# A change to a kernel

A Trainium2 kernel in raw Bass. Each change is traced through the code before it is run; then its result is given, and at the end why.

## The inputs

The reference program's inputs, by name, type and shape:

~~~text
L0_attn_x: float32 [4, 1024, 128]
L0_attn_Wz0: float32 [128, 128]
L0_attn_bz0: float32 [128]
L0_attn_Wh0: float32 [128, 128]
L0_attn_bh0: float32 [128]
L0_attn_Wz1: float32 [128, 128]
L0_attn_bz1: float32 [128]
L0_attn_Wh1: float32 [128, 128]
L0_attn_bh1: float32 [128]
L0_ffn_slot_init: float32 [64, 128]
L0_ffn_w1: float32 [256, 64]
L0_ffn_b1: float32 [64]
L0_ffn_w2: float32 [64, 64]
L0_ffn_b2: float32 [64]
L0_ffn_tau: float32 [1]
L0_ffn_Wih: float32 [384, 128]
L0_ffn_Whh: float32 [384, 128]
L0_ffn_bih: float32 [384]
L0_ffn_bhh: float32 [384]
L0_ffn_wq: float32 [128, 32]
L0_ffn_bq: float32 [32]
L0_ffn_wk: float32 [128, 32]
L0_ffn_bk: float32 [32]
L0_ffn_wv: float32 [128, 128]
L0_ffn_bv: float32 [128]
L0_ffn_ln_g: float32 [128]
L0_ffn_ln_b: float32 [128]
L0_ffn_wvp: float32 [128, 128]
L0_ffn_bvp: float32 [128]
L0_ffn_wo: float32 [128, 128]
L0_ffn_bo: float32 [128]
L1_attn_Wq: float32 [128, 128]
L1_attn_bq: float32 [128]
L1_attn_Wk: float32 [128, 128]
L1_attn_bk: float32 [128]
L1_attn_Wv: float32 [128, 128]
L1_attn_bv: float32 [128]
L1_attn_Wo: float32 [128, 128]
L1_attn_bo: float32 [128]
L1_attn_sample_idx: int32 [35]
L1_ffn_gate_w: float32 [2, 128]
L1_ffn_w1: float32 [2, 128, 512]
L1_ffn_b1: float32 [2, 512]
L1_ffn_w2: float32 [2, 512, 128]
L1_ffn_b2: float32 [2, 128]
L1_ffn_sw1: float32 [128, 512]
L1_ffn_sb1: float32 [512]
L1_ffn_sw2: float32 [512, 128]
L1_ffn_sb2: float32 [128]
L2_attn_Wq: float32 [128, 1024]
L2_attn_bq: float32 [1024]
L2_attn_Wk: float32 [128, 1024]
L2_attn_bk: float32 [1024]
L2_attn_Wv: float32 [128, 1024]
L2_attn_bv: float32 [1024]
L2_attn_Wo: float32 [1024, 128]
L2_attn_bo: float32 [128]
L2_ffn_router_w: float32 [8, 128]
L2_ffn_w13: float32 [8, 128, 512]
L2_ffn_w2: float32 [8, 256, 128]
L3_attn_norm_w: float32 [128]
L3_attn_skip_w: float32 [256, 128]
L3_attn_in_w: float32 [256, 128]
L3_attn_conv_w: float32 [256, 1, 4]
L3_attn_conv_b: float32 [256]
L3_attn_wd1: float32 [64, 256]
L3_attn_wd2: float32 [256, 64]
L3_attn_wd2_b: float32 [256]
L3_attn_wb: float32 [16, 256]
L3_attn_wc: float32 [16, 256]
L3_attn_A_log: float32 [256, 16]
L3_attn_W_D: float32 [256]
L3_attn_out_w: float32 [128, 256]
L3_ffn_Wr: float32 [128, 8]
L3_ffn_br: float32 [8]
L3_ffn_W1: float32 [8, 128, 512]
L3_ffn_b1: float32 [8, 512]
L3_ffn_W2: float32 [8, 512, 128]
L3_ffn_b2: float32 [8, 128]
~~~

## The kernel

This version passes the check below. Parts that the changes do not touch are left out, as marked.

~~~python
import numpy as np
import concourse.bass as bass
from concourse import mybir
from contextlib import ExitStack
F32 = mybir.dt.float32
FR = mybir.dt.float32r
I32 = mybir.dt.int32
ALU = mybir.AluOpType
ACT = mybir.ActivationFunctionType
AX = mybir.AxisListType.X
FILL = -3.0e38
NB, L, D = 4, 1024, 128
T = NB * L
NT = T // 128
CH = 512
NCH = T // CH
GROUPS = [
# ... lines 18 to 37 left out
LATE = 6
# ... lines 39 to 41 left out
XROWS = 8 * T + 8 * 128
# ... lines 43 to 47 left out
    off, at, spans = 0, {}, []
# ... lines 49 to 73 left out
class Sig:
    def __init__(self, lent, keys):
        self.sem, first = lent
        self.keys, self.n = list(keys), 0
        self.place = {k: first + j + 1 for j, k in enumerate(self.keys)}
        assert len(self.place) == len(self.keys), "an event twice"
        lent[1] += len(self.keys)
    def __call__(self, key):
        assert self.keys[self.n] == key, (self.keys[self.n], key)
        self.n += 1
        return self.sem, 1
    def at(self, key):
        return self.sem, self.place[key]
# ... lines 87 to 89 left out
    def wait_ge(self, sem, n):
        if n > self.passed.get(id(sem), 0):
            self.eng.wait_ge(sem, n)
            self.passed[id(sem)] = n
class Arena:
    def __init__(self, mem, memr, size, at=0):
        self.mem, self.memr, self.size, self.o = mem, memr, size, at
    def __call__(self, cols, rows=128, dt=F32):
# ... lines 98 to 105 left out
def ch(ap, i, k=CH):
    return ap[:, i * k:(i + 1) * k]
def tile(ap, i):
    return ap[:, i * 128:(i + 1) * 128]
# ... lines 110 to 116 left out
def build(nc, wp, xT_d, sidx_d, cs_d, vecs_d, dc_d, pad_d, out_d):
    at, spans, WN = place()
    ctx = ExitStack()
    lone = lambda n: ctx.enter_context(nc.semaphore(n))
    sem = Semaphores(lone)
    s_w = [lone(f"s_w{i}") for i in range(len(GROUPS))]
# ... lines 123 to 127 left out
    rows_d = nc.dram_tensor("rows", (NCH, 32, CH), F32).ap()
# ... lines 129 to 135 left out
    sorted_d = nc.dram_tensor("sorted", (XROWS, 144), F32).ap()
    result_d = nc.dram_tensor("results", (YROWS, 128), F32).ap()
# ... lines 138 to 147 left out
    W = mem["W"]
    XT, XK, SM = mem["XT"][:, :], mem["XK"][:, :], mem["SM"][:, :]
    PSALL = nc.alloc_psum_tensor("ps", [128, 4096], F32)[:, :]
    PS = [PSALL[:, i * 512:(i + 1) * 512] for i in range(8)]
    def w(name):
        r, o, c = at[name]
        return W[0:r, o:o + c]
# ... lines 155 to 157 left out
    def mm(out, lhsT, rhs, start=True, stop=True, **k):
        return nc.tensor.matmul(out, lhsT, rhs, start=start, stop=stop, **k)
# ... lines 160 to 163 left out
    turn = lambda out, x, ident: nc.tensor.transpose(out, x, ident)
    def keep_busy(bank, n):
        for _ in range(n):
            mm(bank, w("ident"), w("WihT")[:, 0:128].unsqueeze(1).to_broadcast([128, 4, 128]))
    def act(out, x, f, bias=0.0, scale=1.0, acc=None):
        if acc is None:
            return nc.scalar.activation(out, x, f, bias=bias, scale=scale)
        return nc.scalar.activation(out, x, f, bias=bias, scale=scale, accum_out=acc)
    acopy = lambda o, a: nc.scalar.copy(o, a)
    copy = lambda o, a: nc.vector.tensor_copy(o, a)
    tt = lambda o, a, b, op: nc.vector.tensor_tensor(o, a, b, op)
    ts = lambda o, a, s1, s2, op0, op1=None: (nc.vector.tensor_scalar(o, a, s1, s2, op0, op1) if op1 is not None
                                             else nc.vector.tensor_scalar(o, a, s1, None, op0))
    stt = lambda o, a, s, b, op0, op1: nc.vector.scalar_tensor_tensor(out=o, in0=a, scalar=s, in1=b, op0=op0, op1=op1)
    gtt = lambda o, a, b, op: nc.gpsimd.tensor_tensor(o, a, b, op)
# ... lines 179 to 228 left out
    def layernorm(k):
        ar = arena()
        junk = [ar(512) for _ in range(2)]
        ss, rs, sd = SM[:, 0:32], SM[:, 32:64], SM[:, 480:512]
        src, plan = XT, ln_plans[k]
        pc, pt = PS[0:4], PS[4:7]
        q4 = lambda ap, i: ap[:, 4 * i:4 * i + 4]
        joined = k == 1
# ... lines 237 to 254 left out
                        r = turn(tile(pt[i % 3], j), tile(XK, 4 * i + j), w("ident"))
# ... lines 256 to 298 left out
    def stage1():
        ar = arena()
# ... lines 301 to 306 left out
        bias = Sig(sem("s1_biases"), ("nb", "bh5"))
        zh = Sig(sem("s1_projected"), seq)
        up, sg = (Sig(sem("s1_" + n), seq) for n in ("update_gate", "gates"))
# ... lines 310 to 312 left out
        before = lambda p, n: seq[p - n]
# ... lines 314 to 379 left out
    def stage2():
        ar = arena()
# ... lines 382 to 399 left out
        ident = w("ident")
        ph = [PS[0], PS[1], PS[5], PS[6]]
        pl = [PS[j][:, 0:256] for j in (2, 3, 7, 0, 1, 2, 3, 7)]
        po = [PS[6], PS[7], PS[2], PS[3]]
# ... lines 404 to 410 left out
        hid, gelu = Sig(sem("s2_hidden"), range(NCH)), Sig(sem("s2_gelu"), range(NCH))
# ... lines 412 to 418 left out
        def pe(e):
# ... lines 420 to 424 left out
            def hidden(i):
                if i >= 4:
                    e.wait_ge(*gelu.at(i - 4))
                mm(ph[i % 4][0:64, :], w1[:, 0:64], ch(XT, i)).then_inc(*hid(i))
            def logits(i):
# ... lines 430 to 655 left out
    def stage3():
        ar = arena()
        NU = 560
        hm, hmT, ident, ones = w("hm"), w("hmT"), w("ident"), w("ones")
# ... lines 660 to 672 left out
        ar.o = mark
# ... lines 674 to 706 left out
        def ahead(args, name):
            made = 0
            for k in range(len(args)):
                out = []
                while made < min(k + 3, len(args)):
                    out.append((name, args[made]))
                    made += 1
                yield out
# ... lines 715 to 725 left out
        def put(b):
            yield [("pos", (b, 0)), ("pos", (b, 1))]
            hots = ahead([(b, i, j) for i in range(2) for j in range(5)], "uhot")
            for i in range(2):
                out = []
                for j in range(5):
                    out += next(hots) + [("put", (b, i, j))]
                    if j % 2:
                        yield out
                        out = []
                yield out + [("placed", (b, i))]
                yield [("oproj", (b, i))]
# ... lines 738 to 740 left out
        plan_b1, plan_b2, plan = [], [], []
        kv0 = keys_values(0)
        for _ in range(4):
# ... lines 744 to 771 left out
        units = ("score", "ptile", "attend")
# ... lines 773 to 801 left out
        bank = lambda s, a: PS[5 + bank3[s, a][0]]
        def bank_free(e, s, a):
            before = bank3[s, a][1]
            if before is not None:
                e.wait_ge(*let_go[before[0]].at(before[1]))
# ... lines 807 to 1116 left out
            nc.vector.tensor_tensor_scan(one64, one64, MT, 0.0, ALU.mult, ALU.add).then_inc(*V("scan"))
# ... lines 1118 to 1146 left out
    def stage4():
        ar, ax = arena(), arena_xk()
        ar.o = 1024 + 2 * 3072
        b2 = SM[:, 92:93]
        Gg, Gh, Gl = ar(128), ar(128, dt=FR), ar(128, dt=FR)
        units = (8, 9, 10, 11, 0, 1, 2, 3, 4, 5, 6, 7)
# ... lines 1153 to 1163 left out
        plan, second, pend = [("x", 0), ("choose", 0)], [], []
# ... lines 1165 to 1181 left out
        nth = {a: j for j, a in enumerate(order)}
        back = lambda a, n: order[nth[a] - n]
        wsum = Sig(sem("s4_sums"), ("gate", "gate high", "gate low", "b2a", "b2", "nb a", "nb"))
        x_high, x_low = Sig(sem("s4_x_high"), range(NCH)), Sig(sem("s4_x_low"), range(NCH))
# ... lines 1186 to 1188 left out
        up_pe = Sig(sem("s4_up"), order)
        high, low = Sig(sem("s4_high"), order), Sig(sem("s4_low"), order)
        q_act = Sig(sem("s4_high_unbiased"), order)
        dn_pe, y_dve = Sig(sem("s4_down"), order), Sig(sem("s4_added"), range(NCH))
# ... lines 1193 to 1333 left out
        act(q4(d_sd, i), q4(d_ss, i), ACT.Sqrt, bias=eps).then_inc(*dev(i))
# ... lines 1335 to 1342 left out
            r = turn(tile(bank, j), rows_of(i)[:, j, 0:128], w("ident"))
# ... lines 1344 to 1365 left out
    def gates_dve(e, i, part, bank=None):
# ... lines 1367 to 1379 left out
            nc.vector.tensor_reduce(q4(d_sm, i), p, AX, ALU.add).then_inc(*sig("sum"))
# ... lines 1381 to 1425 left out
        nc.vector.tensor_reduce(t, s3, AX, ALU.add).then_inc(*sig("both"))
# ... lines 1427 to 1440 left out
    def stage5():
        ar = Arena(mem["TMP"], mem["TMPr"], TN - DCN)
        CS, bvr = ar(1024), ar(1024)
        sets = [tuple(ar(n) for n in (2048, 2048, 1024, 2048, 1040)) for _ in range(2)]
        AM = [ar(512) for _ in range(4)]
# ... lines 1446 to 1449 left out
        co, ident = w("coss"), w("ident")
# ... lines 1451 to 1491 left out
        plan = [("weights", 0), ("x", (0, 0)), ("x", (0, 1))]
# ... lines 1493 to 1541 left out
        bank = lambda s, a: PS[bank2[s, a][0]]
# ... lines 1543 to 1560 left out
        def bank_free(e, s, a):
            before = bank2[s, a][1]
            if before is None:
                return
            s, (m, j) = before
            if s == "key":
                e.wait_ge(*k_act.at((m, j)))
            elif s == "value":
                e.wait_ge(*v_act.at((m, j)))
            elif j == 0:
                e.wait_ge(*q_act.at((m, 1)))
            else:
                e.wait_ge(*q_dve.at((m, 3)))
# ... lines 1574 to 1576 left out
        def pe(e):
            for step, a in plan:
                if step in ("key", "query", "value"):
# ... lines 1580 to 1585 left out
                    wt = lambda o: (wh[:, o:o + 128], wl[:, o:o + 128])
# ... lines 1587 to 1623 left out
                elif step == "out":
# ... lines 1625 to 1627 left out
                    am, po = a4(AM[a % 4]), PS[5 + a % 2]
# ... lines 1629 to 1820 left out
    def stage6():
        ar, ax = Arena(mem["TMP"], mem["TMPr"], TN - DCN), arena_xk()
# ... lines 1823 to 1842 left out
        ident = w("ident")
        NG, NP = NTL // 4, NTL // 2
        bank = {("back", a): PS[0], ("route", a): PS[1], ("centre", b): PS[2], ("back", b): PS[3], ("rank", a): PS[4],
                ("route", b): PS[5], ("rank", b): PS[6]}
        plan = [("split", 0), ("split", 1), ("back", a), ("route", a), ("centre", b), ("gates", a), ("norm", b), ("back", b), ("rank", a),
                ("route", b), ("gates", b), ("rank", b), ("tiles", 0)] + [("split", j) for j in range(2, 12)]
# ... lines 1849 to 1868 left out
        ph, pf, py = PS[1:4], PS[4:6], PS[6:8]
# ... lines 1870 to 1989 left out
            nc.vector.tensor_reduce(ej, g3(GE, NTL), AX, ALU.add).then_inc(*sig("rows"))
# ... lines 1991 to 1994 left out
        def dve(e):
# ... lines 1996 to 2014 left out
            for step, a in walk:
                if step == "turn_x":
                    p = pick.rearrange("p (n v x) -> p n v x", n=4, v=2)
                    rows = xg3[:, 4 * (a % 2):4 * (a % 2) + 4, 128:144].rearrange("p n (v x) -> p n v x", v=2)
# ... lines 2019 to 2046 left out
            def join(i):
# ... lines 2048 to 2069 left out
        def sync(e):
# ... lines 2071 to 2074 left out
            for j in range(NTL):
                if j % 8 == 0:
                    nc.sync.reg_load(regs, trow[0:1, j:j + 8])
                    rows = [nc.sync.snap(r, min_val=0, max_val=XROWS - 128) for r in regs]
# ... lines 2079 to 2081 left out
                nc.sync.dma_start(xg3[:, j % 8, :], sorted_d[bass.ds(rows[j % 8], 128), :]).then_inc(s_rows_in[j % 8], 16)
            weights(LATE).then_inc(s_w[LATE], 16)
            for q in range(NP - YR, NP):
                e.wait_ge(*puts(q))
            back = result_d[0:2 * T, :].rearrange("(h n p) d -> p h n d", h=2, p=128)
            for i in range(NCH):
                if i >= 3:
                    e.wait_ge(*zt.at(i - 3))
                for h in range(2):
                    nc.sync.dma_start(h4(YB[i % 3])[:, h], back[:, h, 4 * i:4 * i + 4, :]).then_inc(s_back[i % 3], 16)
        return dict(pe=pe, dve=dve, act=scalar, pool=pool, sync=sync)
# ... lines 2093 to 2099 stand in the diff
        ar, ax = Arena(mem["TMP"], mem["TMPr"], TN), arena_xk()
        high_at = at["w13"][1] + 1024
        homes = [(arena_w(spans[LATE][1], spans[3][1]), 3), (arena_w(high_at + 4096, spans[4][1]), 2),
                 (arena_w(at["Wz0"][1], spans[0][1]), 1), (arena_w(at["iotau"][1], spans[7][1]), 1)]
        W1h, W1l = mem["Wr"][:, high_at:high_at + 4096], mem["Wr"][:, at["W1"][1]:at["W1"][1] + 4096]
        W1, W2 = w("W1"), w("W2")
# ... lines 2106 to 2108 left out
        more = lambda n: [(spare.pop() if spare else ar)(512) for _ in range(n)]
        Bb, Cr, Ub, Hb, Cb = (more(n) for n in (4, 4, 6, 4, 6))
        narrow = ar(512)
        d1, Bw = narrow[0:64, :], [narrow[64 + 32 * j:96 + 32 * j, :] for j in range(2)]
# ... lines 2113 to 2121 stand in the diff
        Ab, ups, po, Yp, misc = (PS[0], PS[3]), (PS[1], PS[4]), PS[2], PS[5:7], PS[7]
        skT = w("skT")
        by_pool = lambda g: g % 16 % 3 == 1
        table = gates_d[0]
        NORM = {6: ("centre", "square", "root", "norm", "back", "rows", "back2", "rows2"),
                7: ("centre", "square", "root", "norm", "back", "rows", "logits", "logits_out"),
                8: ("centre", "square", "root", "norm", "store")}
        norm = lambda n, i: [(s, (n, i)) for s in NORM[n]]
# ... lines 2130 to 2244 stand in the diff
        s_aexp = Sig(sem("s7_decay_exp"), ("A",))
        sk_pe, sk_act, cv_pe, xt_act, ev_act, gt_dve = (
            Sig(sem("s7_" + n), oe) for n in ("skip_pe", "skip_tanh", "conv_pe", "x_tanh", "x_half", "skip_gate"))
        xs_dve = Sig(sem("s7_x"), of(plan, "shut"))
        I = range(NCH)
        rk_pe, rk_act, bc_pe, ex_act, ln_act, dl_dve, dx_pool, out_pe, res_dve = (
            Sig(sem("s7_" + n), I) for n in ("rank_pe", "rank", "bc_pe", "delta_exp", "delta_log", "delta", "dx", "out_pe", "out"))
        de_pe, mx_act, ab_act = (Sig(sem("s7_delta_" + n), of(plan, "delta")) for n in ("pe", "max", "abs"))
        zg_dve = Sig(sem("s7_y_gated"), [(i, e) for i in I for e in range(2)])
        G = range(GN)
        GE = [(g, e) for g in G for e in range(2)]
        raw_act = Sig(sem("s7_b_rows"), I)
        a_act, u_pool, h_dve, y_pe = (Sig(sem("s7_" + n), GE) for n in ("decay", "input", "state", "y_sum"))
        hc_dve, hc_pool = (Sig(sem("s7_read_" + n), [(g, e) for g, e in GE if by_pool(g) == p]) for n, p in (("dve", False), ("pool", True)))
        read = lambda g, x: (hc_pool if by_pool(g) else hc_dve).at((g, x))
        c_act = Sig(sem("s7_carried"), [(g, e) for g, e in GE if g // 16 % 2 == 0])
        n_cen, n_sq = (Sig(sem("s7_norm_" + n), of(plan, p)) for n, p in (("centred", "centre"), ("squares", "square")))
        n_x = Sig(sem("s7_normed"), [a for a in of(plan, "norm") if a[0] < 8])
        n_last = Sig(sem("last_normed"), I)
        own_copy = lambda a: a[0] != 6 or a[1] >= 2
        n_cp = Sig(sem("s7_norm_copied"), [a for a in of(plan, "square") if own_copy(a)])
        n_va, n_rt, n_tr = (Sig(sem("s7_norm_" + n), of(plan, p)) for n, p in (("variance", "root"), ("root", "root"), ("turned", "back")))
        n_xa, n_tr2, n_xk = (Sig(sem("s7_norm_" + n), of(plan, p)) for n, p in (("rows", "rows"), ("turned2", "back2"), ("rows2", "rows2")))
        n_lg, n_lgs = (Sig(sem("s7_norm_" + n), of(plan, "logits")) for n in ("logits", "logits_kept"))
        taps = Sig(sem("s7_taps"), ("taps",))
        names_r = "logits max shifted sum reciprocal probs top cum below always kept_probs fill kept_or_fill replaced taken kept".split()
        filled = Sig(sem("moe_filled"), ("fill",))
        mr = Sig(sem("moe_route"), [(i, n) for i in I for n in names_r])
# ... lines 2273 to 2289 stand in the diff
        bank_no = lambda s, a: first_bank.get((s, a), 7)
        before, holder = {}, {}
        for t in takers:
# ... lines 2293 to 2299 stand in the diff
            if last is None:
                return
            if last[0] == "centre":
                e.wait_ge(*(n_cp if own_copy(last[1]) else n_x).at(last[1]))
            else:
                e.wait_ge(*let_go[last[0]].at(last[1]))
        scratch = {6: SA, 7: SA, 8: SC}
        def pe(e):
            e.wait_ge(s_w[5], 16)
            for step, a in plan:
                if step == "centre":
                    n, i = a
                    bank_free(e, step, a)
# ... lines 2313 to 2319 stand in the diff
                elif step == "back":
                    n, i = a
                    bank_free(e, step, a)
                    e.wait_ge(*n_x.at(a))
                    for j in range(4):
                        r = turn(tile(bank(step, a), j), tile(SA, j), w("ident"))
                    r.then_inc(*n_tr(a))
                elif step == "logits":
                    i = a[1]
                    bank_free(e, step, a)
                    e.wait_ge(*n_xa.at(a))
                    e.wait_ge(s_w[LATE], 16)
                    for j in range(4):
                        r = mm(misc[:, 8 * j:8 * j + 8], tile(XT, 4 * i + j), w("Wr"))
                    r.then_inc(*n_lg(a))
                elif step == "back2":
                    n, i = a
                    bank_free(e, step, a)
                    for j in range(4):
                        r = turn(tile(bank(step, a), j), tile(SB, j), w("ident"))
                    r.then_inc(*n_tr2(a))
                elif step == "open":
                    i, x = a
# ... lines 2343 to 2360 stand in the diff
                    for x in range(2):
                        r = mm(bank(step, a)[0:64, :], w("wd1T")[:, x * 64:(x + 1) * 64], ch(sets[a % 2][1], x), x == 0, x == 1)
                    r.then_inc(*rk_pe(a))
                elif step == "bc":
                    bank_free(e, step, a)
# ... lines 2366 to 2368 left out
                elif step == "delta":
                    i, x = a
                    bank_free(e, step, a)
                    e.wait_ge(*rk_act.at(i))
                    mm(bank(step, a), tile(w("wd2T"), x), d1).then_inc(*de_pe(a))
                elif step == "tail":
                    g, x = a
                    i, n = divmod(g, 16)
                    e.wait_ge(*read(g, x))
# ... lines 2378 to 2385 left out
                    mm(Yp[x], w("ident"), Cb[(2 * g + x) % 6], False, n == 15).then_inc(*y_pe(a))
                elif step == "out":
                    bank_free(e, step, a)
                    e.wait_ge(*zg_dve.at((a, 1)))
# ... lines 2390 to 2408 stand in the diff
                    for j in range(4):
                        r = turn(tile(misc[0:8, :], j), wk[:, 8 * j:8 * j + 8], w("ident"))
                    r.then_inc(*rw_pe(a))
                elif step == "up":
# ... lines 2413 to 2435 stand in the diff
                e.wait_ge(*h_dve.at((g, x)))
                acopy(car[:, j:j + 1], Hb[(2 * g + x) % 4][:, 511:512]).then_inc(*c_act((g, x)))
        def scalar(e):
            e.wait_ge(s_w[5], 16)
            act(negA, w("Alog"), ACT.Exp).then_inc(*s_aexp("A"))
            e.wait_ge(*const.at("A"))
            for step, a in plan:
                if step == "square":
                    n, i = a
                    x = bank("centre", a)
                    e.wait_ge(*n_cen.at(a))
                    if own_copy(a):
                        if n == 8 and i:
                            e.wait_ge(s_out, 16 * i)
                        acopy(scratch[n], x).then_inc(*n_cp(a))
# ... lines 2451 to 2496 left out
                elif step == "softplus":
# ... lines 2498 to 2503 left out
                    act(ch(ev, x), bank("delta", a), ACT.Abs, bias=w("wd2b")[:, x:x + 1]).then_inc(*ab_act(a))
                elif step == "exp":
                    e.wait_ge(*ab_act.at((a, 1)))
                    act(ev, ev, ACT.Exp, scale=-1.0).then_inc(*ex_act(a))
                elif step == "log":
                    e.wait_ge(*ex_act.at(a))
                    act(ev, ev, ACT.Ln, bias=1.0).then_inc(*ln_act(a))
                elif step == "bc_out":
# ... lines 2512 to 2514 left out
                    acopy(Bw[a % 2], bank("bc", a)[0:32, :]).then_inc(*raw_act(a))
                elif step == "decay":
                    g, x = a
                    i, n = divmod(g, 16)
# ... lines 2519 to 2521 left out
                        e.wait_ge(*h_dve.at((g - 1, x)))
                    act(Ab[x], ch(sets[i % 2][2], x), ACT.Exp, scale=negA[:, x * 16 + n:x * 16 + n + 1]).then_inc(*a_act(a))
# ... lines 2524 to 2532 stand in the diff
                        e.wait_ge(*up_pe.at((a - 2, 7, 3)))
                    acopy(xparts[a % 2][0], ch(XT, a)).then_inc(*x_high(a))
                elif step == "shift":
                    e.wait_ge(*mr.at((a, "shifted")))
                    act(lg, lg, ACT.Exp).then_inc(*mr_exp(a))
                elif step == "row_out":
# ... lines 2539 to 2545 stand in the diff
            l3 = g3(lg, 4)
            e.wait_ge(*n_lgs.at((7, i)))
            tt(l3, l3, w("brr").unsqueeze(1).to_broadcast([128, 4, 8]), ALU.add).then_inc(*sig("logits"))
            done("logits")
# ... lines 2550 to 2552 left out
        def probs(e, i):
# ... lines 2554 to 2556 left out
            nc.vector.tensor_reduce(l_s, l3, AX, ALU.add).then_inc(*sig("sum"))
            done("sum")
# ... lines 2559 to 2561 left out
            tt(p3, l3, spread(l_s, 8), ALU.mult).then_inc(*sig("probs"))
        def route(e, i, r):
# ... lines 2564 to 2595 left out
        def dve(e):
# ... lines 2597 to 2600 left out
                last = ts(tile(WDd, x), w("ident"), w("WD")[:, x:x + 1], None, ALU.mult)
# ... lines 2602 to 2607 left out
            for step, a in plan:
# ... lines 2609 to 2623 left out
                elif step == "scan":
# ... lines 2625 to 2634 left out
                    if g >= 2:
                        e.wait_ge(*read(g - 2, x))
                    nc.vector.tensor_tensor_scan(Hb[q % 4], Ab[x], Ub[q % 6], first, ALU.mult, ALU.add).then_inc(*h_dve(a))
                elif step == "read" and not by_pool(a[0]):
# ... lines 2639 to 2645 left out
                elif step == "output":
                    i, x = a
                    sk, xs, dl, dx = sets[i % 2]
# ... lines 2649 to 2652 left out
                    stt(z, Yp[x], 0.5, ch(sk, x), ALU.mult, ALU.mult).then_inc(*zg_dve(a))
                elif step == "result":
                    x = ch(XT, a)
# ... lines 2656 to 2687 stand in the diff
                    tt(g3(SC, 4), g3(SC, 4), spread(root(i)[:, 0:4], 128), ALU.mult).then_inc(*n_last(i))
        def pool(e):
            e.wait_ge(s_eps, 2)
            for step, a in plan:
                if step == "root":
# ... lines 2693 to 2699 left out
                    gtt(r, r, power if n == 6 else power[:, 0:4], ALU.pow).then_inc(*n_rt(a))
                elif step == "dx":
                    sk, xs, dl, dx = sets[a % 2]
                    e.wait_ge(*dl_dve.at(a))
                    gtt(dx, dl, xs, ALU.mult).then_inc(*dx_pool(a))
                elif step == "head":
                    i, n = divmod(a, 16)
                    dx = sets[i % 2][3]
                    e.wait_ge(s_row_in[a % 4], 16 * (a // 4 + 1))
                    e.wait_ge(*dx_pool.at(i))
                    for x in range(2):
# ... lines 2711 to 2713 left out
                        gtt(Ub[q % 6], ch(dx, x), Bb[a % 4], ALU.mult).then_inc(*u_pool((a, x)))
                elif step == "read" and by_pool(a[0]):
# ... lines 2716 to 2721 left out
                    gtt(Cb[q % 6], Cr[g % 4], Hb[q % 4], ALU.mult).then_inc(*hc_pool(a))
                elif step == "weights":
                    e.wait_ge(*w_high.at(a))
                    gtt(ch(W1l, a), ch(W1, a), ch(W1h, a).bitcast(F32), ALU.subtract).then_inc(*w_low(a))
                elif step == "split":
# ... lines 2727 to 2732 stand in the diff
            for step, a in plan:
                if step == "head":
                    i, n = divmod(a, 16)
# ... lines 2736 to 2742 left out
                    if a >= 4:
                        e.wait_ge(*read(a - 4, 1))
                    nc.sync.dma_start(Cr[a % 4], rows_d[i, 16 + n:17 + n, :].partition_broadcast(128)).then_inc(s_row_in[4 + a % 4], 16)
                elif step == "row_out":
                    e.wait_ge(*rw_act.at(a))
                    nc.sync.dma_start(table[:, 512 * a:512 * a + 512], RW).then_inc(s_gst[a % 2], 16)
                elif step == "fetch":
# ... lines 2750 to 2757 stand in the diff
                    e.wait_ge(*n_last.at(i))
                    nc.sync.dma_start(out_d.rearrange("b (n p) d -> p (b n) d", p=128)[:, 4 * i:4 * i + 4, :], g3(SC, 4)).then_inc(s_out, 16)
# ... lines 2760 to 2766 left out
    weights = lambda g: nc.sync.dma_start(W[:, spans[g][0]:spans[g][1]], wp[:, src[g]:src[g] + spans[g][1] - spans[g][0]])
# ... lines 2768 to 2803 left out
    def _(engine):
# ... lines 2805 to 2810 left out
        for x in range(8):
            rows = sorted_d[x * T:(x + 1) * T, :].rearrange("(n p) d -> n p d", p=128)
            nc.sync.dma_start(rows, pad_d.unsqueeze(0).to_broadcast([T // 128, 128, 144])).then_inc(s_pad, 16)
        rows = sorted_d[8 * T:XROWS, :].rearrange("(n p) d -> n p d", p=128)
# ... lines 2815 to 2847 left out
    before = (p[:, None] < p[None, :]) * 1.0
# ... lines 2849 to 2854 left out
def kernel(**inputs):
    from concourse import bacc as _bacc
    from concourse.bass_utils import run_bass_kernel_spmd as _run
    I = {k: np.asarray(v) for k, v in inputs.items()}
# ... lines 2859 to 2927 left out
~~~

## The check

Each version is built for the chip and then run in the instruction-level simulator with its race detector on. The run must end, and the outputs must be finite and agree with the reference within bounds. A version can fail by a data race, a semaphore race, a deadlock, NaN or inf, wrong values, a read of memory that it has not written, or a refusal by the build. The simulator fills memory that was never written with NaN and refuses most reads of bytes that still belong to an earlier tile. The race detector takes semaphore waits and drains, with what follows from them, as order. Queue order serves between TensorE's matmuls and transposes, except in the row-tile case below; on another engine it does not order a compute instruction's write after an earlier compute instruction's read, whatever the distance. It also counts as data races, when nothing orders them, two engines on one PSUM bank and 32-partition quadrant, reads included; two matmuls from different row tiles of one tiling mode into one bank and quadrant; and two Pool instructions in which different Q7 cores both read or both write the same 16 partitions, the cores being counted from each operand's start partition. A wait on an engine's compute instruction covers its earlier compute instructions. Most reads of SBUF or PSUM bytes last written under another tensor's name are refused, padding included.

## Change 1, to the kernel above

~~~diff
--- before.py
+++ after.py
@@ -2093,7 +2093,7 @@
     Wtap = w("w13")[:, 0:1024]
     def scan_moe_stage():
         negA, car, ss = SM[:, 244:276], SM[:, 276:308], SM[:, 0:32]
-        cb, nB1 = SM[:, 328:330], SM[:, 340:372]
+        cb = SM[:, 328:330]
         root = lambda i: SM[:, 372 + 8 * i:380 + 8 * i]
         q4 = lambda ap, i: ap[:, 4 * i:4 * i + 4]
         GN = NCH * 16
@@ -2113,9 +2113,10 @@
         WDd = ar(256)
         xparts = [(ar(512, dt=FR), ar(512, dt=FR)) for _ in range(2)]
         hg = [ar(512) for _ in range(4)]
+        yg = [ar(512) for _ in range(2)]
         XN, SA, SB, SC = ax(1024), ax(512), ax(512), ax(512)
         gd = [ax(512) for _ in range(3)]
-        RW, CT, cb8 = ar(512, 8), ar(128, 8), ar(8)
+        RW = ar(512, 8)
         lg, pr, V8, R, rp, cum, msk, wk = (ar(n) for n in (32, 64, 32, 64, 32, 32, 32, 32))
         l_m, l_s = SM[:, 96:100], SM[:, 100:104]
         xn = lambda i: ch(XN, i % 2)
@@ -2130,115 +2131,127 @@
         units = [(i, x, c) for i in range(NCH) for x in range(8) for c in range(4)]
         NU = len(units)
         nth = {a: j for j, a in enumerate(units)}
-        first_unit = 16 + 13
+        first_unit = 32 + 22
         beside = {}
-        def put(g, half, *steps):
-            beside.setdefault((g, half), []).extend(steps)
-        def prepare(i, g):
-            put(g, 0, ("conv", (i, 0)), ("conv_out", (i, 0)))
-            put(g, 1, ("shut", (i, 0)))
-            put(g + 1, 0, ("conv", (i, 1)), ("conv_out", (i, 1)))
-            put(g + 2, 0, ("shut", (i, 1)))
-            put(g + 4, 0, ("rank", i), ("rank_out", i))
-            put(g + 5, 0, ("bc", i), ("bc_out", i))
-            put(g + 6, 0, ("delta", (i, 0)), ("softplus", (i, 0)))
-            put(g + 7, 0, ("delta", (i, 1)), ("softplus", (i, 1)))
-            put(g + 7, 1, ("exp", i))
-            put(g + 8, 0, ("log", i))
-            put(g + 9, 1, ("dx", i))
-        def skip_gate(i, g):
-            put(g, 0, ("open", (i, 0)), ("open_out", (i, 0)))
-            put(g, 1, ("gate", (i, 0)))
-            put(g + 1, 1, ("open", (i, 1)), ("open_out", (i, 1)))
-            put(g + 2, 0, ("gate", (i, 1)))
-        def hand_over(i, g):
+        def put(q, *steps):
+            beside.setdefault(q, []).extend(steps)
+        def prepare(i, q):
+            put(q, ("conv", (i, 0)))
+            put(q + 1, ("conv2", (i, 0)))
+            put(q + 2, ("conv_out", (i, 0)), ("conv", (i, 1)))
+            put(q + 3, ("conv2", (i, 1)))
+            put(q + 4, ("conv_out", (i, 1)), ("shut", (i, 0)))
+            put(q + 6, ("shut", (i, 1)))
+            put(q + 8, ("rank", i))
+            put(q + 9, ("rank_out", i), ("bc", i))
+            put(q + 10, ("bc_out", i))
+            put(q + 11, ("delta", (i, 0)))
+            put(q + 12, ("softplus", (i, 0)))
+            put(q + 13, ("delta", (i, 1)))
+            put(q + 14, ("softplus", (i, 1)))
+            put(q + 15, ("exp", i))
+            put(q + 16, ("log", i))
+            put(q + 18, ("dx", i))
+        def skip_gate(i, q):
+            put(q + 18, ("open", (i, 0)))
+            put(q + 19, ("open_out", (i, 0)))
+            put(q + 20, ("gate", (i, 0)))
+            put(q + 21, ("open", (i, 1)))
+            put(q + 22, ("open_out", (i, 1)))
+            put(q + 23, ("gate", (i, 1)))
+        def hand_over(i, q):
             n = norm(7, i)
-            put(g + 3, 0, ("out", i))
-            put(g + 3, 1, ("result", i))
-            put(g + 4, 1, *n[0:3])
-            put(g + 6, 0, n[3])
-            put(g + 6, 1, *n[4:6])
-            put(g + 7, 1, *n[6:8])
-            put(g + 8, 0, ("split", i))
-            put(g + 8, 1, ("shift", i))
-            put(g + 9, 0, ("probs", i))
-            put(g + 9, 1, ("route", (i, 0)))
-            put(g + 10, 0, ("route", (i, 1)))
-            put(g + 10, 1, ("route", (i, 2)), ("row", i), ("row_out", i))
-            put(g + 11, 0, *[("fetch", 8 * i + q) for q in range(2 if i else 3)])
-        def norm_ahead(i, g):
+            put(q + 5, ("out", i))
+            put(q + 6, ("result", i))
+            put(q + 7, n[0])
+            put(q + 8, n[1])
+            put(q + 9, n[2])
+            put(q + 10, n[3])
+            put(q + 12, n[4])
+            put(q + 13, n[5])
+            put(q + 14, n[6])
+            put(q + 15, n[7], ("split", i))
+            put(q + 16, ("shift", i))
+            put(q + 18, ("probs", i))
+            put(q + 19, ("route", (i, 0)))
+            put(q + 20, ("route", (i, 1)))
+            put(q + 22, ("route", (i, 2)))
+            put(q + 24, ("row", i))
+            put(q + 25, ("row_out", i), *[("fetch", 8 * i + k) for k in range(2 if i else 3)])
+        def norm_ahead(i, q):
             n = norm(6, i)
-            put(g + 11, 1, *n[0:3])
-            put(g + 12, 1, n[3])
-            put(g + 13, 0, *n[4:6])
-            put(g + 14, 0, *n[6:8])
+            put(q + 17, n[0])
+            put(q + 18, n[1])
+            put(q + 20, n[2])
+            put(q + 21, n[3])
+            put(q + 25, n[4])
+            put(q + 26, n[5])
+            put(q + 28, n[6])
+            put(q + 29, n[7])
+        def last_norm(i, q):
+            n = norm(8, i)
+            put(q + 26, n[0])
+            put(q + 27, n[1])
+            put(q + 28, n[2])
+            put(q + 30, *n[3:5])
         both = lambda s: [(s, (0, 0)), (s, (0, 1))]
-        plan = norm(6, 0) + both("conv") + both("conv_out") + both("shut") + norm(6, 1)[:3]
+        plan = norm(6, 0) + both("conv")[:1] + both("conv2")[:1] + both("conv")[1:] + both("conv2")[1:] + both("conv_out")
+        plan += both("shut") + norm(6, 1)[:3]
         plan += [("rank", 0), ("bc", 0), ("rank_out", 0), ("bc_out", 0)] + both("delta")
         plan += [("softplus", (0, 0)), ("softplus", (0, 1)), ("exp", 0), ("log", 0), ("dx", 0)]
-        put(-1, 0, norm(6, 1)[3])
-        put(0, 0, *norm(6, 1)[4:])
-        skip_gate(0, 4)
-        for i in range(NCH):
+        put(-2, norm(6, 1)[3])
+        put(-1, *norm(6, 1)[4:])
+        for i in range(NCH + 1):
+            q = 32 * i
+            if i >= 1:
+                hand_over(i - 1, q)
+            if i < NCH:
+                skip_gate(i, q)
             if i + 1 < NCH:
-                prepare(i + 1, 16 * i if i else 2)
-                skip_gate(i + 1, 16 * i + 12 if i else 14)
+                prepare(i + 1, q)
             if i + 2 < NCH:
-                norm_ahead(i + 2, 16 * i)
-            hand_over(i, 16 * (i + 1))
-            if i + 1 < NCH:
-                g = first_unit + 16 * (i + 1)
-                put(g + 1, 1, *norm(8, i)[0:3])
-                put(g + 2, 0, *norm(8, i)[3:5])
-        put(9, 0, ("bias_negated", 0))
-        for p in range(4):
-            put(10 + p, 1, ("bias", p))
-        put(14, 1, ("bias_sum", 0), ("bias_turn", 0), ("bias_rows", 0))
+                norm_ahead(i + 2, q)
+            if i >= 2:
+                last_norm(i - 2, q)
         for x in range(8):
-            put(17 + x, 1, ("weights", x))
+            put(35 + 2 * x, ("weights", x))
         def ahead(j):
-            if j >= NU:
+            if not 0 <= j < NU:
                 return []
             i, x, c = units[j]
             return ([("fetch", 8 * i + 2)] if i and x == c == 0 else []) + [("up", units[j])]
-        def behind(j):
-            i, x, c = units[j]
-            return [("hid", units[j])] + ([("fetch", 8 * i + x + 3)] if c == 3 and x < 5 else [])
+        def hidden(j):
+            return [("hid", units[j])] if 0 <= j < NU else []
         def down(j):
-            if j < 0:
+            return [("down", units[j])] if 0 <= j < NU else []
+        def gated(j):
+            if not 0 <= j < NU or units[j][2] < 3:
                 return []
             i, x, c = units[j]
-            out = [("bias_in", i)] if x == c == 0 else []
-            return out + [("down", units[j])] + ([("join", i)] if x == 7 and c == 3 else [])
-        for g in range(-2, GN + 16):
-            u = 2 * (g - first_unit)
-            if u == 0:
-                plan += ahead(0)
-            if g + 2 < GN:
+            return [("gated", (i, x))] + ([("fetch", 8 * i + x + 3)] if x < 5 else [])
+        def joined(j):
+            return [("join", units[j][0:2])] if 0 <= j < NU and units[j][2] == 3 else []
+        for q in range(-4, first_unit + NU + 4):
+            (g, s), u = divmod(q, 2), q - first_unit
+            if s == 0 and 0 <= g + 2 < GN:
                 plan.append(("head", g + 2))
-            for s in range(2):
-                if 0 <= g < GN:
-                    plan.append(("scan", (g, s)))
-                if 0 <= g + 1 < GN:
-                    plan.append(("decay", (g + 1, s)))
-                if s and 0 <= g < GN:
+            plan += ahead(u + 1) + hidden(u)
+            if 0 <= g < GN:
+                plan.append(("scan", (g, s)))
+                if s:
                     plan.append(("read", (g, 0)))
-                if u >= 0:
-                    plan += behind(u + s)
-                if 0 <= g - 2 < GN:
-                    plan.append(("tail", (g - 2, s)))
-                    if (g - 2) % 16 == 15:
-                        plan.append(("output", ((g - 2) // 16, s)))
-                if u >= 0:
-                    plan += ahead(u + s + 1)
-                plan += beside.pop((g, s), [])
-                if s and 0 <= g < GN:
-                    plan.append(("read", (g, 1)))
-                if u >= 0:
-                    plan += down(u + s - 1)
-        for j in range(2 * (GN + 16 - first_unit), NU):
-            plan += behind(j) + ahead(j + 1) + down(j - 1)
-        plan += down(NU - 1) + norm(8, NCH - 1)
+            plan += gated(u - 2) + joined(u - 3)
+            if 0 <= g - 2 < GN:
+                plan.append(("tail", (g - 2, s)))
+                if (g - 2) % 16 == 15:
+                    plan.append(("output", ((g - 2) // 16, s)))
+            plan += beside.pop(q, [])
+            if 0 <= g + 1 < GN:
+                plan.append(("decay", (g + 1, s)))
+            if s and 0 <= g < GN:
+                plan.append(("read", (g, 1)))
+            plan += down(u - 1)
+        plan += norm(8, NCH - 1)
         assert not beside, beside
         oe = of(plan, "open")
         const = Sig(sem("s7_constants"), ("bias", "A", "diagonals"))
@@ -2273,17 +2286,17 @@
         mr_exp, rw_pe, rw_act = (Sig(sem("moe_" + n), I) for n in ("route_exp", "rows_pe", "rows"))
         x_high, x_low = Sig(sem("moe_x_high"), I), Sig(sem("moe_x_low"), I)
         w_high, w_low = Sig(sem("moe_weights_high"), range(8)), Sig(sem("moe_weights_low"), range(8))
-        nb_dve, bi_pe, bi_dve, bi_turn, bi_act = (Sig(sem("moe_bias_" + n), (0,)) for n in ("negated", "pe", "sum", "turned", "rows"))
-        up_pe, hid_dve, dn_pe = (Sig(sem("moe_" + n), units) for n in ("up", "hidden", "down"))
-        ct_pe, join_dve = Sig(sem("moe_bias_in"), I), Sig(sem("moe_joined"), I)
+        up_pe, hid_act, dn_pe = (Sig(sem("moe_" + n), units) for n in ("up", "hidden", "down"))
+        experts = [(i, x) for i in I for x in range(8)]
+        gy_dve, join_pool = Sig(sem("moe_gated"), experts), Sig(sem("moe_joined"), experts)
         stored_at = lambda i: (s_gst[i % 2], 16 * (i // 2 + 1))
         fetched_at = lambda q: (s_gin[q % 3], 16 * (q // 3 + 1))
         takers = []
         for s, a in plan:
-            if s in ("open", "conv", "rank", "bc", "delta", "centre", "back", "back2", "logits", "out", "row", "bias_turn") or (s, a) == ("bias", 0):
+            if s in ("open", "conv", "rank", "bc", "delta", "centre", "back", "back2", "logits", "out", "row"):
                 takers.append((s, a))
         first_bank = {("conv", (0, 0)): 7, ("conv", (0, 1)): 5, ("rank", 0): 6, ("bc", 0): 4, ("delta", (0, 0)): 7, ("delta", (0, 1)): 5,
-                      ("bias", 0): 2, ("bias_turn", 0): 2}
+                      }
         for i in range(2):
             for s in ("centre", "back", "back2"):
                 first_bank[s, (6, i)] = 2
@@ -2293,7 +2306,7 @@
             before[t] = holder.get(bank_no(*t))
             holder[bank_no(*t)] = t
         let_go = {"open": gt_dve, "conv": ev_act, "rank": rk_act, "bc": raw_act, "delta": ab_act, "back": n_xa, "back2": n_xk,
-                  "logits": n_lgs, "out": res_dve, "row": rw_act, "bias": bi_dve, "bias_turn": bi_act}
+                  "logits": n_lgs, "out": res_dve, "row": rw_act}
         bank = lambda s, a: PS[bank_no(s, a)]
         def bank_free(e, s, a):
             last = before[s, a]
@@ -2313,7 +2326,7 @@
                     if n == 7:
                         e.wait_ge(*res_dve.at(i))
                     elif n == 8:
-                        e.wait_ge(*join_dve.at(i))
+                        e.wait_ge(*join_pool.at((i, 7)))
                     for j in range(4):
                         r = mm(tile(bank(step, a), j), tile(XT, 4 * i + j), w("cen"))
                     r.then_inc(*n_cen(a))
@@ -2343,18 +2356,20 @@
                     bank_free(e, step, a)
                     e.wait_ge(*n_xk.at((6, i)))
                     mm(bank(step, a), tile(skT, x), xn(i)).then_inc(*sk_pe(a))
-                elif step == "conv":
+                elif step in ("conv", "conv2"):
                     i, x = a
-                    bank_free(e, step, a)
-                    e.wait_ge(*taps.at("taps"))
-                    e.wait_ge(*n_xk.at((6, i)))
-                    for back in range(4):
+                    if step == "conv":
+                        bank_free(e, step, a)
+                        e.wait_ge(*taps.at("taps"))
+                        e.wait_ge(*n_xk.at((6, i)))
+                    for back in ((0, 1) if step == "conv" else (2, 3)):
                         wt = Wtap[:, (3 - back) * 256 + 128 * x:(3 - back) * 256 + 128 * x + 128]
                         if i % 2:
-                            r = mm(bank(step, a), wt, XN[:, 512 - back:1024 - back], back == 0, back == 3)
+                            r = mm(bank("conv", a), wt, XN[:, 512 - back:1024 - back], back == 0, back == 3)
                         else:
-                            r = mm(bank(step, a)[:, back:512], wt, XN[:, 0:512 - back], back == 0, back == 3)
-                    r.then_inc(*cv_pe(a))
+                            r = mm(bank("conv", a)[:, back:512], wt, XN[:, 0:512 - back], back == 0, back == 3)
+                    if step == "conv2":
+                        r.then_inc(*cv_pe(a))
                 elif step == "rank":
                     bank_free(e, step, a)
                     e.wait_ge(*xs_dve.at((a, 1)))
@@ -2390,19 +2405,6 @@
                     for x in range(2):
                         r = mm(misc, tile(w("outT"), x), ch(sets[a % 2][2], x), x == 0, x == 1)
                     r.then_inc(*out_pe(a))
-                elif step == "bias":
-                    if a == 0:
-                        bank_free(e, step, a)
-                        e.wait_ge(s_w[LATE], 16)
-                    for x in (2 * a, 2 * a + 1):
-                        for c in range(4):
-                            j = 4 * x + c
-                            r = mm(po[:, x:x + 1], tile(W2, j), w("B1")[:, j:j + 1], c == 0, c == 3)
-                    if a == 3:
-                        r.then_inc(*bi_pe(0))
-                elif step == "bias_turn":
-                    bank_free(e, step, a)
-                    turn(po[0:8, 0:128], cb8, w("ident")).then_inc(*bi_turn(0))
                 elif step == "row":
                     bank_free(e, step, a)
                     e.wait_ge(*mr.at((a, "kept")))
@@ -2413,23 +2415,19 @@
                     i, x, c = a
                     n = nth[a]
                     if n >= 2:
-                        e.wait_ge(*hid_dve.at(units[n - 2]))
+                        e.wait_ge(*hid_act.at(units[n - 2]))
                     elif n == 1:
                         e.wait_ge(*raw_act.at(0))
                     e.wait_ge(*w_low.at(x))
                     e.wait_ge(*x_low.at(i))
                     o = slice(512 * x + 128 * c, 512 * x + 128 * c + 128)
                     mm3(ups[n % 2], (W1h[:, o], W1l[:, o]), xparts[i % 2]).then_inc(*up_pe(a))
-                elif step == "bias_in":
-                    e.wait_ge(*rw_act.at(a))
-                    e.wait_ge(*bi_act.at(0))
-                    if a:
-                        e.wait_ge(*join_dve.at(a - 1))
-                    mm(po, CT, RW, True, False).then_inc(*ct_pe(a))
                 elif step == "down":
                     i, x, c = a
-                    e.wait_ge(*hid_dve.at(a))
-                    mm(po, tile(W2, 4 * x + c), hg[nth[a] % 4], False, x == 7 and c == 3).then_inc(*dn_pe(a))
+                    e.wait_ge(*hid_act.at(a))
+                    if c == 0 and i + x:
+                        e.wait_ge(*gy_dve.at(experts[8 * i + x - 1]))
+                    mm(po, tile(W2, 4 * x + c), hg[nth[a] % 4], c == 0, c == 3).then_inc(*dn_pe(a))
         def carry(e, g, x):
             if g >= 0 and g // 16 % 2 == 0:
                 j = x * 16 + g % 16
@@ -2524,9 +2522,13 @@
                 elif step == "weights":
                     e.wait_ge(s_w[LATE], 16)
                     acopy(ch(W1h, a), ch(W1, a)).then_inc(*w_high(a))
-                elif step == "bias_rows":
-                    e.wait_ge(*bi_turn.at(0))
-                    acopy(CT, po[0:8, 0:128]).then_inc(*bi_act(0))
+                elif step == "hid":
+                    i, x, c = a
+                    n, unit = nth[a], 4 * x + c
+                    e.wait_ge(*up_pe.at(a))
+                    if n >= 4:
+                        e.wait_ge(*dn_pe.at(units[n - 4]))
+                    act(hg[n % 4], ups[n % 2], ACT.Relu, bias=w("B1")[:, unit:unit + 1]).then_inc(*hid_act(a))
                 elif step == "split":
                     e.wait_ge(*n_xa.at((7, a)))
                     if a >= 2:
@@ -2539,7 +2541,6 @@
                     e.wait_ge(*rw_pe.at(a))
                     if a:
                         e.wait_ge(*stored_at(a - 1))
-                        e.wait_ge(*ct_pe.at(a - 1))
                     acopy(RW, misc[0:8, :]).then_inc(*rw_act(a))
         def shift(e, i):
             sig, done = lambda n: mr((i, n)), lambda n: e.wait_ge(*mr.at((i, n)))
@@ -2656,32 +2657,20 @@
                     e.wait_ge(*out_pe.at(a))
                     e.wait_ge(*n_xa.at((6, a)))
                     stt(x, x, 2.0, misc, ALU.mult, ALU.add).then_inc(*res_dve(a))
-                elif step == "bias_negated":
-                    e.wait_ge(s_w[LATE], 16)
-                    ts(nB1, w("B1"), -1.0, None, ALU.mult).then_inc(*nb_dve(0))
-                elif step == "bias_sum":
-                    e.wait_ge(*bi_pe.at(0))
-                    tt(cb8, po[:, 0:8], w("B2"), ALU.add).then_inc(*bi_dve(0))
                 elif step == "shift":
                     shift(e, a)
                 elif step == "probs":
                     probs(e, a)
                 elif step == "route":
                     route(e, *a)
-                elif step == "hid":
-                    i, x, c = a
-                    n, q, unit = nth[a], 8 * i + x, 4 * x + c
-                    e.wait_ge(*nb_dve.at(0))
-                    e.wait_ge(*up_pe.at(a))
+                elif step == "gated":
+                    i, x = a
+                    q = 8 * i + x
+                    e.wait_ge(*dn_pe.at((i, x, 3)))
                     e.wait_ge(*fetched_at(q))
-                    if n >= 4:
-                        e.wait_ge(*dn_pe.at(units[n - 4]))
-                    stt(hg[n % 4], ups[n % 2], nB1[:, unit:unit + 1], gd[q % 3], ALU.max, ALU.mult).then_inc(*hid_dve(a))
-                elif step == "join":
-                    x = ch(XT, a)
-                    e.wait_ge(*dn_pe.at((a, 7, 3)))
-                    e.wait_ge(*x_low.at(a))
-                    tt(x, po, x, ALU.add).then_inc(*join_dve(a))
+                    if q >= 2:
+                        e.wait_ge(*join_pool.at(experts[q - 2]))
+                    stt(yg[q % 2], po, w("B2")[:, x:x + 1], gd[q % 3], ALU.add, ALU.mult).then_inc(*gy_dve(a))
                 elif step == "norm" and a[0] == 8:
                     i = a[1]
                     e.wait_ge(*n_rt.at(a))
@@ -2727,6 +2716,14 @@
                     xh, xl = xparts[a % 2]
                     e.wait_ge(*x_high.at(a))
                     gtt(xl, ch(XT, a), xh.bitcast(F32), ALU.subtract).then_inc(*x_low(a))
+                elif step == "join":
+                    i, x = a
+                    e.wait_ge(*gy_dve.at(a))
+                    if x:
+                        e.wait_ge(*join_pool.at((i, x - 1)))
+                    else:
+                        e.wait_ge(*x_low.at(i))
+                    gtt(ch(XT, i), ch(XT, i), yg[(8 * i + x) % 2], ALU.add).then_inc(*join_pool(a))
         def sync(e):
             e.wait_ge(*dt_up.at(NTL - 1))
             nc.sync.dma_start(Wtap, vecs_d[2:3, :].partition_broadcast(128)).then_inc(s_conv, 16)
@@ -2750,8 +2747,7 @@
                     i, x = divmod(a, 8)
                     e.wait_ge(*stored_at(i))
                     if a >= 3:
-                        j, y = divmod(a - 3, 8)
-                        e.wait_ge(*hid_dve.at((j, y, 3)))
+                        e.wait_ge(*gy_dve.at(experts[a - 3]))
                     nc.sync.dma_start(gd[a % 3], table[x:x + 1, 512 * i:512 * i + 512].partition_broadcast(128)).then_inc(s_gin[a % 3], 16)
                 elif step == "store":
                     i = a[1]
~~~

### Trace

1. The hunks, in order.
- 2093: `nB1` dropped.
- 2113: `yg` added (2 × 512 columns of `ar`); `CT` and `cb8` dropped.
- 2130: the plan is re-indexed by half-step `q`, with `first_unit = 54`. New steps are `conv2` and `gated`, `join` is per expert, and the bias steps are gone.
- 2273: Sigs `hid_act`, `gy_dve`, `join_pool`; bias takers of bank 2 dropped.
- 2293: `let_go` trimmed.
- 2313: centre 8 waits on `join_pool (i, 7)`.
- 2343: conv split into two steps on one bank.
- 2390: bias matmuls dropped.
- 2413: `up` and `down` wait on `hid_act`; `po` (PS[2]) becomes one group per expert.
- 2524: `hid` on ScalarE, from `ups` into `hg`.
- 2539: the `ct_pe` wait dropped.
- 2656: `gated` on VectorE, from `po` and `gd` into `yg`.
- 2727: `join` on Pool into `XT`.
- 2750: `fetch` waits on `gy_dve`.

2. Plan positions. NU = 8·8·4 = 256, `u = q - 54`, and q runs from -4 to 313. For unit j, `up` sits at q = 53+j, `hid` at 54+j, `down` at 55+j, `gated` at 56+j and `join` at 57+j. `hand_over(i - 1, q)` with `q = 32 * i` puts chunk c at base 32c+32. So `split` is at 32c+47, `row` at 32c+56, and `row_out` with its fetches at 32c+57. The `put` keys span -2 to 256+30 = 286, inside the loop, so `assert not beside` holds.

3. Sig order. `cv_pe` is keyed by `oe`: (0,0), (0,1), (1,0) and so on. `conv2` comes in that order: (0,0) and (0,1) in the prelude, then q+1 and q+3 of each period. `hid_act`, `dn_pe`, `gy_dve` and `join_pool` are raised with rising j. No key assertion trips on the printed lines.

4. Split conv. Does another taker clear bank 7 between `conv` (`back == 0` starts) and `conv2`? Offsets 0→1 and 2→3 of a period hold no other taker. The takers of bank 7 run: conv 0, conv 2, out 5, centre7 7, rank 8, bc 9, delta 11, back7 12, delta 13, logits 14, centre6 17, open 18, open 21, row 24, back6 25, centre8 26, back2 28.
At offsets 12 and 14 the taker is listed before `softplus` in the same slot, and at 18 `open` is listed before `square`. There TensorE waits for a ScalarE step whose printed inputs come from earlier TensorE work, so no cycle forms from these. The remaining `softplus` waits are left out.

5. `po` in bank 2. The removed `bias` step carried `bank_free` for bank 2, last held by `back2 (6,1)` and released by `n_xk`. TensorE's `conv (1,0)` at q = 0 runs `e.wait_ge(*n_xk.at((6, i)))` long before `down` of unit 0 at q = 55, which orders the first write. For later experts, `if c == 0 and i + x: e.wait_ge(*gy_dve.at(experts[8 * i + x - 1]))` applies. For expert 1, `gated (0,0)` is at q = 59, ahead of `down(4)` in the same q. `gated` waits on `dn_pe.at((i, x, 3))`, so the bank changes hands cleanly both ways.

6. `hid` on ScalarE. It reads `ups[n % 2]` after `up_pe.at(a)`. `up` n ≥ 2 waits on `hid_act` of n-2 (q = 52+n, before 53+n). `hg[n % 4]` is rewritten after `dn_pe.at(units[n - 4])`. `B1` is covered by ScalarE's own `e.wait_ge(s_w[LATE], 16)` in `weights` at q = 35. An fp32 PSUM input with a [128,1] bias is legal there.

7. `yg` and `XT`. `yg[q % 2]` is written by `gated` and read by `join` after `gy_dve.at(a)`. It is rewritten after `join_pool.at(experts[q - 2])`. All Pool operands are SBUF tiles starting at partition 0, so each core keeps its own partitions. Joins chain on `join_pool (i, x - 1)`. The first waits on `x_low.at(i)`, which followed `x_high`. TensorE's `logits` read of `XT` precedes through route → `rw_act` → store → fetch → `gated`. Centre 8 of chunk 0 is at q = 64+26 = 90 and join (0,7) at 57+31 = 88, so that wait points backwards. The arena size for the net 888 extra columns is in lines left out.

8. `up` inputs. `w_low(x)` comes at q = 35+2x, up to 49, before 53. `x_low(i)` comes at 32i+47, before 32i+53. `split a` waits on `up_pe (a-2,7,3)` at 32a+20. These all look backwards in the plan.

9. Fetches on the sync queue. Every fetch begins with `e.wait_ge(*stored_at(i))`, where `stored_at = lambda i: (s_gst[i % 2], 16 * (i // 2 + 1))`. The printed increment is the same queue's `row_out` DMA, `.then_inc(s_gst[a % 2], 16)`. Is each fetch placed after its chunk's store?
- Chunk 0: `row_out` at q = 57, followed in the same `put` by fetches 0, 1 and 2. Fetches 3 to 7 come from `gated` at q = 59, 63, 67, 71 and 75, each directly after the `gy_dve` event it waits on. These are sound.
- Chunk 1: fetches 8 and 9 follow `row_out 1` at q = 64+25 = 89. They wait on `gy_dve` of experts 5 and 6 (q = 79 and 83), also sound.
- Fetch 10 comes from `ahead(j)`: `[("fetch", 8 * i + 2)] if i and x == c == 0`. That is j = 32, reached by `ahead(u + 1)` at u = 31, q = 85. It waits for `s_gst[1] >= 16`.

The only earlier store, `row_out 0`, raises `s_gst[0]`. The first increment of `s_gst[1]` is `row_out 1` at q = 89, four half-steps behind the wait in the same instruction stream. The sync queue stops at q = 85 and never issues the DMA that would release it.

10. Cross-check with the passing plan. There `ahead(32)` fell at g = 29+15 = 44 and `row_out 1` at g = 32+10 = 42, so the store came first. The change moves the units earlier (54 against 58 half-steps) and `row_out` later (offset 25 against 21), which reverses the order. The same inversion holds for every i ≥ 1 (32i+53 against 32i+57, up to 277 against 281). Fetch 10 is the first one met.

11. What follows. `head 45` at q = 86 sits behind the stalled wait, so its row DMAs are never issued. Pool blocks on `s_row_in`, the scan blocks on its input, and `gated (1,0)` blocks on `fetched_at(8)`. No output chunk is stored, since `store 0` is at q = 94.

12. Weighing. The self-wait on the sync queue at fetch 10 is certain on every schedule and rests on printed lines. An arena overflow at build, or a race before q = 85 in steps whose waits are left out, is possible but is shown by no printed line. The new accesses of steps 5 to 8 each close on a quoted wait. The forecast is that the run hangs with sync waiting on `s_gst[1] >= 16`.

Verdict before the run: it deadlocks (chance of passing: 2 in 100).

### Result

The version deadlocked.

~~~text
DeadlockException: Deadlock detected!
simulate(): machine quiescent with 44 timeline(s) still parked — deadlock:
  core 0 I-16823: parked on SemWait { wait: SyncWait { sync_type: semaphore, id: 228, ant_name: Some("s3_attend_out"), wait_mode: sem_ge_imm, wait_value: Some(112), wait_reg: None }, receive_overhead_ns: 11 }
  core 0 I-21961: parked on SemWait { wait: SyncWait { sync_type: semaphore, id: 229, ant_name: Some("s3_attend_mask"), wait_mode: sem_ge_imm, wait_value: Some(125), wait_reg: None }, receive_overhead_ns: 8 }
  core 0 I-24742: parked on SemWait { wait: SyncWait { sync_type: semaphore, id: 122, ant_name: Some("s_row_in1"), wait_mode: sem_ge_imm, wait_value: Some(192), wait_reg: None }, receive_overhead_ns: 35 }
  core 0 I-26361: parked on SemWait { wait: SyncWait { sync_type: semaphore, id: 130, ant_name: Some("s_gate_stored1"), wait_mode: sem_ge_imm, wait_value: Some(16), wait_reg: None }, receive_overhead_ns: 0 }
  core 0 I-9423: parked on SemWait { wait: SyncWait { sync_type: semaphore, id: 244, ant_name: Some("moe_joined"), wait_mode: sem_ge_imm, wait_value: Some(8), wait_reg: None }, receive_overhead_ns: 29 }
[cut]
~~~

## Trying a fix

Step 9 found this fault. I-26361 is parked on s_gate_stored1 at 16, the wait of fetch 10; s_row_in1 at 192 is head 45, and moe_joined at 8 likely join (0,7). The list is cut. Fetch 8i+2 must follow `row_out` i, beside its two siblings.

~~~diff
--- before.py
+++ after.py
@@ -2178,5 +2178,5 @@
             put(q + 22, ("route", (i, 2)))
             put(q + 24, ("row", i))
-            put(q + 25, ("row_out", i), *[("fetch", 8 * i + k) for k in range(2 if i else 3)])
+            put(q + 25, ("row_out", i), *[("fetch", 8 * i + k) for k in range(3)])
         def norm_ahead(i, q):
             n = norm(6, i)
@@ -2219,6 +2219,5 @@
             if not 0 <= j < NU:
                 return []
-            i, x, c = units[j]
-            return ([("fetch", 8 * i + 2)] if i and x == c == 0 else []) + [("up", units[j])]
+            return [("up", units[j])]
         def hidden(j):
             return [("hid", units[j])] if 0 <= j < NU else []
~~~

Fetches 8i to 8i+2 now follow `row_out` i at q = 32i+57. The latest `gy_dve` they need, of expert 8i-1, stands at 32i+55, and their first reader `gated (i,0)` at 32i+59. Fetch numbers still rise, each issued once, so the `s_gin` counts hold. No tile or event is added. The stopped run never reached the later half-steps, so a race or wrong value there remains the main risk; the printed waits suggest none. Chance of passing: 83 in 100.

The patched version passed the check.

The run confirms that the stall at fetch 10 is gone and that no second fault lay behind it in the check; the patched version was not run on a chip. The patch cures the fault: each chunk's first three fetches follow their store, and every wait stays. It gives up no part of the change; the placing of fetch 8i+2 beside its first `up`, which it drops, already stood in the kernel before. The word "still" above is wrong of the version that stalled: there fetch 10 stood ahead of fetches 8 and 9, and the patch restores the rising order. The hunks were not tested one by one.

## Why change 1 failed

The rule comes from the code: a wait that stands ahead of its only increment in one stream never passes. Before the change, the plan's order alone protected these lines, since the store stood ahead of the fetch in the sync queue; no wait did. A chip would hang too (not run): the Trainium skill, "DMA: Bandwidth & Descriptors", says semaphore waits happen on the issuing sequencer before dispatch.

The trace in hindsight. Steps 9 and 10 decided it, and both hold. One clause of step 11 is false: `gated (1,0)` at q = 91 never reaches its wait on `fetched_at(8)`. VectorE stops before it, at the scan of group 45 at q = 90, whose input Pool's stalled `head 45` never writes; the scan's own wait for it is in lines left out. The earlier wait of `gated`, `dn_pe.at((i, x, 3))`, could not pass either, since TensorE's centre 8 at q = 90 waits for join (0,7), which stands behind `head 45` on Pool. Step 4 rested in part on left-out `softplus` waits and step 7 on the unprinted arena size. The build succeeded and the run reached the stall, which settles the space doubt. The patched version keeps the conv split, `po`, `hg`, `yg` and `join` lines unchanged and passed, so the checker found no fault in what steps 4 to 8 accept.

To carry over. When a change re-times a step plan, compute the plan position of each semaphore wait and of the increments that it needs, for every chunk and not only the first, wherever both stand in the same queue.
